# A change to a kernel

A Trainium2 kernel in raw Bass. Each change is traced through the code before it is run; then its result is given, and at the end why.

## The inputs

From the reference program:

~~~python
kernel_name = 'mk_gnn_resnorm_d1_gnn_r16_4ca5b6'
~~~

The reference program's inputs, by name, type and shape:

~~~text
x: float32 [3125, 768]
src: int32 [53125]
dst: int32 [53125]
edge_type_3: int32 [53125]
L0_gnn_W1: float32 [3, 768, 768]
L0_gnn_q1: float32 [768, 4]
L0_gnn_k1: float32 [768, 4]
L0_gnn_b1: float32 [768]
L0_gnn_W2: float32 [3, 768, 768]
L0_gnn_q2: float32 [768, 1]
L0_gnn_k2: float32 [768, 1]
L0_gnn_b2: float32 [768]
~~~

## The kernel

This version passes the check below. Parts that the changes do not touch are left out, as marked.

~~~python
from contextlib import ExitStack
import concourse.bass as bass
from concourse import mybir
F32 = mybir.dt.float32
BF16 = mybir.dt.bfloat16
I32 = mybir.dt.int32
I16 = mybir.dt.int16
ALU = mybir.AluOpType
ACT = mybir.ActivationFunctionType
AX = mybir.AxisListType
P = 128
BIG = 1.0e38
# ... lines 13 to 15 left out
ROOT_GUESS = float(0x5F3759DF)
ROOT_STEPS = 3
def ends_of(sizes):
    return [sum(sizes[:i + 1]) for i in range(len(sizes))]
def rgat_kernel(nc, x, xt, src, dst, etype, W1, w1t, q1, k1, b1, W2, q2, k2, b2, out):
    N, D = x.shape
    E = src.shape[0]
    R = W1.shape[0]
    DC = D // P
    HALF = D // 2
    TN = 125
    NT = N // TN
    assert NT * TN == N and DC * P == D
    ETILES = -(-E // P)
    STEPS = E // P + NT
    RC = 4
    ROWS = STEPS // RC
    RL = RC * P
    assert ROWS * RC == STEPS and ROWS <= P
    EROWS = ETILES // RC
    assert EROWS * RC == ETILES
# ... lines 37 to 42 left out
    assert HCOLS * TN == E and HROUNDS * NT == HCOLS and HROUNDS == R * DC - 1
# ... lines 44 to 46 left out
    GS = 8
    KG = 11
    assert STEPS % GS == 0 and STEPS % (2 * KG) == 0
    U = 5
# ... lines 51 to 53 left out
    assert NT % U == 0 and NT // U >= R + 2 and DC % 3 == 0 and DC % 2 == 0
    PAT = [0, 1, 2, 0, 1]
    HEADS = [q1.shape[1], q2.shape[1]]
    HM = max(HEADS)
    HWS = [D // h + (1 if h > 1 else 2) for h in HEADS]
    ROWW = [h * w for h, w in zip(HEADS, HWS)]
    RW = max(ROWW)
    NQK = 2 * R * HM
    PIECE = D // HM
    UNIT = [(r, h * HALF, HALF) for r in range(R) for h in range(2)]
    UNITS = len(UNIT)
    DBANKS = 6
    FIRST_BANKS = 3
    SOFT, CROSS = 6, 7
    SG = 2 * R
    STAGED = [1 + len(range(i, NT * R, SG)) for i in range(SG)]
# ... lines 70 to 89 stand in the diff
    etab = nc.dram_tensor("edge_table", (ETILES * P, 3), F32, kind="Internal").ap()
    qfill = [nc.dram_tensor(f"q_fill{l}", (STEPS * P + N, R * HEADS[l]), F32, kind="Internal").ap() for l in range(2)]
    ktab = [nc.dram_tensor(f"k_table{l}", (N * R, HEADS[l]), F32, kind="Internal").ap() for l in range(2)]
    xrtab = [nc.dram_tensor(f"xr_table{l}", (N * R, ROWW[l]), F32, kind="Internal").ap() for l in range(2)]
    src_places = nc.dram_tensor("src_places", (ROWS, P), BF16, kind="Internal").ap()
    step_tiles = nc.dram_tensor("step_tiles", (STEPS,), I16, kind="Internal").ap()
# ... lines 96 to 98 left out
    with ctx:
        def sb(name, shape, dt=F32):
            return ctx.enter_context(nc.sbuf_tensor(name, shape, dt))
        def sem(name):
            return ctx.enter_context(nc.semaphore(name))
        banks = ctx.enter_context(nc.psum_tensor("banks", [P, 8, 512], F32))
        bank = [banks[:, i, :] for i in range(8)]
# ... lines 106 to 114 left out
        E_BANK = [SOFT, CROSS, SOFT, CROSS]
        qk_node = sb("qk_node", [P, NT, 2 * R * HM])
        qkw = sb("qkw", [P, DC, 2, HM])
        row_idx = sb("row_idx", [P, STEPS], I32)
        dloc = sb("dloc", [P, STEPS + AHEAD])
        wE = sb("wE", [P, STEPS + AHEAD, HM])
        acc_at = sb("acc_at", [RC, ROWS], I32)
        tile_end = sb("tile_end", [1, NT], I32)
        ev = wE[0:ROWS, 0:RC * P * 3 // HM, :].rearrange("r a b -> r (a b)").rearrange("r (c j a) -> r c j a", c=RC, a=3)
# ... lines 124 to 126 left out
        flag = sb("flag", [R * HM, 8, ROWS + 1])
# ... lines 128 to 131 left out
        iota_n = sb("iota_n", [P, TN])
        start_at = sb("start_at", [P, NT], I32)
        small = sb("small", [P, 512])
        zeros = big[:, 0:STEPS * R * HM]
        qf_raw = big[0:ROWS, 0:RL * R * HM]
        o = RL * R * HM
        qf = big[0:ROWS, o:o + RL * R * HM].rearrange("r (q x) -> r q x", x=RL)
# ... lines 139 to 150 left out
        o += RL * R * HM
        ALPHA_AT = o
        alpha = big[0:ROWS, o:o + HM * RL].rearrange("r (h x) -> r h x", h=HM)
        o += HM * RL
        AMAX_AT = o
        amax = big[0:ROWS, o:o + HM * RL].rearrange("r (h x) -> r h x", h=HM)
        o += HM * RL
        K_AT = o
        k_edge = big[:, o:o + STEPS * HM]
        o += STEPS * HM
# ... lines 161 to 165 left out
        gathered = [[RC * r + c for c in range(RC) for r in range(ROWS - (FOUND[l] if c == RC - 1 else 0))] for l in range(2)]
        def k_at(l, st):
            at = st % RC * ROWS + st // RC
            return k_edge[:, at * HEADS[l]:(at + 1) * HEADS[l]]
        def k_landed(l, c, g):
            return sum(1 for n, st in enumerate(gathered[l]) if st % RC <= c and n // KG % 2 == g)
# ... lines 172 to 178 stand in the diff
                    big[:, ends[1]:ends[2]].rearrange("p (k x) -> p k x", k=2),
                    [big[:, ends[2] + i * FOUND[l]:ends[2] + (i + 1) * FOUND[l]] for i in range(6)], ends[-1])
        lo_t, lo_y, lo_n, lo_p, lo_i, lo_b = (big[0:ROWS, AMAX_AT + D + i * P:AMAX_AT + D + (i + 1) * P] for i in range(6))
        lo_b = lo_b.bitcast(BF16)[:, 0:P]
        key = big[0:ROWS, o:o + RL]
        MASKS_AT = o
        last_only, first_only = key, big[0:ROWS, o + RL:o + 2 * RL]
        assert o + 2 * RL <= ACCW
        gaps = rel[:, 0:AHEAD * TN].rearrange("p (s n) -> p s n", s=AHEAD)
        one_hots = [work[:, sum(WORK) - AHEAD * h * TN:].rearrange("p (s h n) -> p s h n", s=AHEAD, h=h) for h in HEADS]
        hot = work[:, sum(WORK) - AHEAD * (HM + 1) * TN:sum(WORK) - AHEAD * HM * TN].rearrange("p (s n) -> p s n", s=AHEAD)
        assert AHEAD * (HM + 1) * TN <= WORK[2]
        SLOTS = 4
        slots = banks.rearrange("p (s b) x -> p s (b x)", s=SLOTS)
        spare = [(max(RL * R * HM + RL * R, looking_room(1)[-1]), ALPHA_AT), (ALPHA_AT + RL, AMAX_AT),
                 (AMAX_AT + RL, K_AT), (K_AT + STEPS, K_AT + STEPS * HM)]
        early = [big[0:TN, at:at + D] for a, b in spare for at in range(a, b - D + 1, D)]
# ... lines 196 to 203 left out
        tile_of = big[0:1, K_AT:K_AT + STEPS // 2].bitcast(I16)
        assert (2 * U + 1) * D <= WORK[0] and EARLY + U < NT
        def slot_sum(t):
            return slots[0:TN, (t + 1) % SLOTS, :].rearrange("p (b x) -> p b x", b=2)[:, :, 0:ROWW[1] - HALF]
# ... lines 208 to 219 left out
        def w_cols(r, first, n):
            return wsb[:, :, NQK + r * D + first:NQK + r * D + first + n]
        def qk_cols(l):
            n = 2 * R * HEADS[l]
            return wsb[:, :, NQK - n:NQK].rearrange("p c (a r h) -> p c a r h", a=2, r=R)
        def x_room(i):
            at = i * D if (i + 1) * D <= RL * R * HM else AMAX_AT - (ROOMS - i) * D
            assert at + D <= AMAX_AT and AMAX_AT - 2 * D >= o1 + 3 * ORDER_C
            return big[:, at:at + DC * TN]
        def w_slot(i):
            at = (AMAX_AT, K_AT, K_AT + D)[i]
            assert AMAX_AT + D <= K_AT and K_AT + 2 * D <= MASKS_AT
            return big[:, at:at + D]
        def x_slot(k):
            return xring[:, k, :] if k < 3 else ring[:, 2 * k - 1, 0:D]
        def xT_slot(k, rows):
            flat = xT[:, k, :] if k < 3 else xring[:, k, :]
# ... lines 237 to 242 stand in the diff
            _at[0] += n
            assert _at[0] <= 512
            return slice(_at[0] - n, _at[0])
        c_cnt, c_tot = cols(NT + 1), cols(NT + 1)
        c_inc, c_rp, c_y, c_f, c_St, c_cur = (cols(NT) for _ in range(6))
        c_it, c_t125, c_trash = (cols(NT) for _ in range(3))
        c_sio, c_ts, c_is, c_t8, c_tn, c_ta, c_t1 = (cols(RC) for _ in range(7))
        c_ends = cols(2 * R * HM)
        c_last = cols(R * HM)
        c_carry = cols(R * HM)
        c_z = cols(NT * HM)
# ... lines 254 to 269 left out
        shared = {n: sem(n) for n in
                  ("ones_set q_scattered q_loaded k_stored k_ready qend_ready qend_turned qcarry_ready qcarry_turned "
                   "qcarry_taken k_added turned_taken w0_loaded end_ready end_turned carry_ready carry_turned diff_ready e_ready w_ready sums_zeroed "
                   "brow_loaded w_loaded k_turned e_turned S_built flat_copied flat_turned "
                   "q_used places_loaded places_hot looked k_taken k_found").split()}
# ... lines 275 to 295 left out
        def node_sum(l, t):
            return heads(big[0:TN, bass.ds(t * ROWW[l], ROWW[l])], HEADS[l])[:, :, 0:D // HEADS[l]]
        def turns(eng, total, per):
            n = total // per
            with eng.Fori(0, n - 1) as i:
# ... lines 301 to 304 left out
        def _(sp):
# ... lines 306 to 332 left out
            for l in range(2):
# ... lines 334 to 370 left out
                def load_dense(after, tile, k):
                    sp.wait_ge(s["dense_done"], 2 * UNITS + UNITS * (after + 1))
                    sp.dma_start(xT_slot(k, TN).rearrange("p c n -> p (c n)"), xT_place(tile)
                                 ).then_inc(s["drow_loaded"][k], 16)
                def store_dense(n, odd, tile):
                    for r in range(R):
                        slot = R * odd + r
                        sp.wait_ge(s["dense_out"], DBANKS + UNITS * n + 2 * r + 2)
# ... lines 379 to 397 left out
                if l == 0:
                    spread = STEPS // (WT + 4)
                    sp.wait_ge(s["dense_done"], UNITS * (NT + 2))
# ... lines 401 to 405 left out
                else:
                    sp.wait_ge(s["dense_done"], UNITS * (NT + 2))
# ... lines 408 to 423 left out
        def _(pe):
            for l in range(2):
                s = LS[l]
                H = HEADS[l]
                HW = HWS[l]
                W0 = WT if l == 0 else 0
                def x_turn(i, k):
# ... lines 431 to 433 left out
                    for c in range(DC):
                        last = pe.transpose(turned_chunks(PAT[k])[:, c * P:c * P + TN],
                                            tile[0:TN, c * P:(c + 1) * P], ident[0:TN, 0:TN])
                    last.then_inc(s["xT_turned"], 1)
                def products(acc, chunks):
                    for c in range(DC):
                        last = pe.matmul(bank[acc][0:2 * R * H, 0:TN], wsb[:, c, NQK - 2 * R * H:NQK], chunks[:, c, :],
                                         start=(c == 0), stop=(c == DC - 1))
                    last.then_inc(s["qk_done"], 1)
                def w_products(n):
# ... lines 444 to 446 left out
                    for c in range(DC):
                        last = pe.matmul(bank[5 + n % 2][0:P, 0:2 * H], chunks[:, c, :], qkw[:, c, :, :],
                                         start=(c == 0), stop=(c == DC - 1))
                    last.then_inc(s["qk_done"], 1)
# ... lines 451 to 476 left out
                def hist(n):
                    for part in range(3):
                        pe.wait_ge(hot_ready, 3 * n + part + 1)
                        for j in range(HPARTS[part]):
                            last = pe.matmul(bank[7][0:NT, 0:TN], hhi[part][:, j, :], hlo[part][:, j, :],
                                             start=False, stop=False)
                        last.then_inc(hot_used, 1)
# ... lines 484 to 530 left out
                else:
# ... lines 532 to 535 left out
                    x_turns(0, first=True)
                    with pe.Fori(1, NT // U - 1) as i:
# ... lines 538 to 541 left out
                def turn_rows():
# ... lines 543 to 547 left out
                    ends = small[0:ROWS, c_ends]
                    pe.transpose(bank[4][0:RC, 256:256 + ROWS], small[0:ROWS, c_ta], ident[0:ROWS, 0:ROWS])
                    pe.transpose(bank[4][0:R * HM, 384:384 + ROWS], ends[:, 0:R * HM], ident[0:ROWS, 0:ROWS])
                    pe.transpose(bank[5][0:R * HM, 0:ROWS], ends[:, R * HM:2 * R * HM], ident[0:ROWS, 0:ROWS]
# ... lines 552 to 554 left out
                def dense(n, k, between=(), n_early=None):
                    for u, (r, first, n_cols) in enumerate(UNIT):
                        if l == 0 and n_early == 0 and u % 2 == 0:
                            pe.wait_ge(w1_loaded[r], 16 * DC)
                        if n_early == 0:
                            pe.wait_ge(s["dense_out"], DBANKS - FIRST_BANKS + u + 1)
                        elif n_early == 1 and u < FIRST_BANKS:
                            pe.wait_ge(s["dense_out"], DBANKS + FIRST_BANKS + u + 1)
                        else:
                            pe.wait_ge(s["dense_out"], UNITS * n + u + 1)
                        if l == 0 and n_early == 1 and u == FIRST_BANKS:
                            pe.wait_ge(s["turned_taken"], 1)
                        b = u % FIRST_BANKS if n_early == 0 else u
                        for c in range(DC):
                            last = pe.matmul(bank[b][0:TN, 0:n_cols], xT_slot(k, TN)[:, c, :],
                                             w_cols(r, first, n_cols)[:, c, :],
                                             start=(c == 0), stop=(c == DC - 1))
                        last.then_inc(s["dense_done"], 1)
                        if u in between:
                            between[u]()
                def dense_pair(i, between=()):
                    for k in range(2):
                        pe.wait_ge(s["drow_loaded"][k], 16 * (l * PAIRS + i + 1))
                        dense(U + 2 * i + k, k, {u: between[2 * i + k, u] for u in range(UNITS)
# ... lines 579 to 605 stand in the diff
                    pe.transpose(bank[CROSS][0:R * H, 0:ROWS], small[0:ROWS, c_last][:, 0:R * H], ident[0:ROWS, 0:ROWS]
                                 ).then_inc(s["qend_turned"], 1)
                def turn_q_carry():
                    pe.wait_ge(s["qcarry_ready"], l + 1)
# ... lines 610 to 624 stand in the diff
                def turn_k(c):
                    if c > 0:
                        pe.wait_ge(s["k_added"], RC * l + c)
# ... lines 628 to 634 stand in the diff
                    last.then_inc(s["k_turned"], 1)
                def turn_ends():
                    pe.wait_ge(s["end_ready"], l + 1)
                    pe.transpose(bank[SOFT][0:H, 0:ROWS], small[0:ROWS, c_last][:, 0:H], ident[0:ROWS, 0:ROWS])
                    pe.transpose(bank[SOFT][0:H, P:P + ROWS], small[0:ROWS, c_last][:, H:2 * H], ident[0:ROWS, 0:ROWS]
# ... lines 640 to 645 left out
                def turn_e(h):
# ... lines 647 to 649 left out
                    for c in range(RC):
                        last = pe.transpose(bank[E_BANK[h]][:, c * ROWS:(c + 1) * ROWS], amax[:, h, c * P:(c + 1) * P],
                                            ident[0:ROWS, 0:ROWS])
                    last.then_inc(s["e_turned"], 1)
                meets = [lambda c=c: turn_k(c) for c in range(RC)]
                meets += [turn_ends, turn_carry]
                if H > 1:
                    spots = [(18, 2), (18, 3), (18, 4), (18, 5), (19, 2), (19, 3)]
                else:
                    meets.append(lambda: turn_e(0))
                    spots = [(17, 4), (17, 5), (18, 0), (18, 1), (18, 2), (18, 3), (19, 2)]
                pe.sem_inc(s["step_done"], GS)
                for i in range(PAIRS - 2, PAIRS):
                    dense_pair(i, dict(zip(spots, meets)))
                if H > 1:
                    for h in range(H):
                        turn_e(h)
                pe.wait_ge(s["dense_out"], DBANKS + UNITS * NT)
                pe.wait_ge(s["w_ready"], HM + 1 + l)
                if l == 0:
                    HB2 = ROWW[l] // 2
                    with pe.Fori(0, STEPS // GS) as i:
                        for j in range(GS):
# ... lines 673 to 677 left out
                            for half in range(2):
                                for m in range(H // 2):
                                    h = half * (H // 2) + m
                                    last = pe.matmul(bank[2 * slot + half][0:TN, m * HW:(m + 1) * HW],
# ... lines 682 to 684 left out
                            last.then_inc(s["step_done"], 1)
                else:
                    sums = banks.rearrange("p b x -> p (b x)")
# ... lines 688 to 691 left out
                    for st in range(STEPS):
                        at = (tiles % SLOTS) * (512 * 8 // SLOTS)
# ... lines 694 to 696 left out
                        pe.matmul(sums[0:TN, bass.ds(at, HALF)], one_hots[l][:, st % AHEAD, 0, :],
                                  ring[:, st % GS, 0:HALF], start=False, stop=False, skip_group_check=True)
                        if st + 1 < STEPS:
                            tiles = tile_count(st + 1)
                        pe.matmul(sums[0:TN, bass.ds(at + 512, ROWW[l] - HALF)], one_hots[l][:, st % AHEAD, 0, :],
                                  ring[:, st % GS, HALF:ROWW[l]], start=False, stop=False, skip_group_check=True
                                  ).then_inc(s["step_done"], 1)
        @block.scalar
        def _(act):
# ... lines 706 to 708 left out
            for a, arr in enumerate((q1, k1)):
# ... lines 710 to 714 left out
            nc.scalar.copy(lo_numbers, iota_n[0:TN, :]).then_inc(numbers_set, 1)
            act.wait_ge(consts_ready, 2)
            nc.scalar.copy(zeros, small[:, c_zero].to_broadcast([P, STEPS * R * HM])).then_inc(zeros_set, 1)
            for l in range(2):
                s = LS[l]
                H = HEADS[l]
# ... lines 721 to 723 left out
                act.sem_inc(s["dense_out"], DBANKS)
# ... lines 725 to 733 left out
                def exp_hidden(t, k):
                    act.wait_ge(LS[0]["h_ready"], t + 1)
                    gate(LS[0]["u_ready"], t + 1)
                    nc.scalar.activation(heads(ring[0:TN, PAT[k], 0:D], HEADS[0]), node_sum(0, t), ACT.Exp,
# ... lines 738 to 742 left out
                def take_nodes(t):
                    gate(s["flat_turned"], l * NT + t + 2)
                    nc.scalar.copy(qk_node[0:TN, bass.ds(t, 1), 0:2 * R * H].rearrange("p a b -> p (a b)"),
                                   bank[6][0:TN, 256:256 + 2 * R * H]).then_inc(s["qk_copied"], 1)
                def store_k(i):
                    act.wait_ge(s["qk_copied"], 2 + (WT if l == 0 else 0) + U * i + U)
                    for a, b in PARTS:
                        act.dma_start(ktab[l].rearrange("(t p r) h -> p t (r h)", p=TN, r=R)[a:b, bass.ds(U * i, U), :],
                                      qk_node[a:b, bass.ds(U * i, U), R * H:2 * R * H]).then_inc(s["k_stored"], 16)
# ... lines 752 to 755 left out
                def first_nodes(t):
                    gate(s["flat_turned"], t + 2)
                    nc.scalar.copy(qk_node[0:TN, t, 0:2 * R * H], bank[3 + t % 2][0:TN, 0:2 * R * H]).then_inc(s["qk_copied"], 1)
                def x_turns(i, last_turn=False, first=False):
                    for k in range(U):
# ... lines 761 to 767 left out
                        if k > 0 or not first:
                            take_nodes(t - 1)
                        if k == 0 and not first:
# ... lines 771 to 784 left out
                else:
# ... lines 786 to 789 left out
                    x_turns(0, first=True)
                    with act.Fori(1, NT // U - 1) as i:
# ... lines 792 to 795 left out
                if l == 0:
                    nc.scalar.activation(ring[0:TN, 0:SG, 0:ROWW[0]].rearrange("p u (h w) -> p u h w", h=H)[:, :, :, D // H:HW0],
                                         small[0:TN, c_less].unsqueeze(2).unsqueeze(3).to_broadcast([TN, SG, H, HW0 - D // H]),
                                         ACT.Copy, scale=-1.0).then_inc(s["ones_set"], 1)
                act.sem_inc(s["dense_done"], 2 * UNITS)
# ... lines 801 to 803 left out
                def take_dense(n, half, odd, between=(), first_tile=False):
                    for u, (r, first, n_cols) in enumerate(UNIT):
# ... lines 806 to 808 left out
                        act.wait_ge(s["dense_done"], 2 * UNITS + UNITS * n + u + 1)
                        o_ = ring[0:TN, slot, first:first + n_cols]
                        i_ = bank[u % FIRST_BANKS if first_tile else u][0:TN, 0:n_cols]
                        if H > 1:
                            h0, nh = first // PIECE, n_cols // PIECE
                            o_ = heads(ring[0:TN, slot, 0:ROWW[l]], H)[:, h0:h0 + nh, 0:PIECE]
                            i_ = heads(i_, nh)
                        nc.scalar.copy(o_, i_).then_inc(s["dense_out"], 1)
                        if u in between:
                            between[u]()
# ... lines 819 to 825 stand in the diff
                act.wait_ge(places_stored, 16)
                act.wait_ge(s["q_used"], l + 1)
                act.dma_start(looking_room(l)[0], src_places[ROWS - FOUND[l]:ROWS, :].rearrange("r e -> (r e)"
                                                                                             ).partition_broadcast(P)
                              ).then_inc(s["places_loaded"], 16)
                with act.Fori(middle, NT // 2) as i:
# ... lines 832 to 834 left out
                if H > 1:
                    act.wait_ge(s["w_ready"], HM + 1 + l)
                    with act.Fori(0, STEPS // GS) as i:
                        for j in range(GS):
# ... lines 839 to 842 left out
                            for h in range(H):
                                last = nc.scalar.activation(one_hots[l][:, slot, h, :], hot[:, slot, :], ACT.Copy,
                                                            scale=wE[:, bass.ds(st, 1), h:h + 1].rearrange("p a b -> p (a b)"))
                            last.then_inc(s["S_built"], 1)
                if l == 1:
                    act.wait_ge(s["w_ready"], HM + 1 + l)
                    act.sem_inc(s["hot_built"], AHEAD)
                    def distance(st, slot):
                        nc.scalar.activation(gaps[:, slot, :], iota_n[:, :], ACT.Abs, scale=-1.0,
                                             bias=dloc[:, bass.ds(st, 1)]).then_inc(s["gap_set"], 1)
                    distance(0, 0)
                    for i, last_turn in turns(act, STEPS, GS):
# ... lines 855 to 866 left out
        def _(pool):
            chain = [0]
            def link(ins):
                chain[0] += 1
                ins.then_inc(pool_step, 1)
                pool.wait_ge(pool_step, chain[0])
# ... lines 873 to 875 left out
            link(nc.gpsimd.iota(iota_n[:, :], [[1, TN]], base=0, channel_multiplier=0,
# ... lines 877 to 890 left out
            link(nc.gpsimd.iota(small[:, c_trash], [[TN, NT]], base=STEPS * P, channel_multiplier=1,
# ... lines 892 to 908 left out
            for m in range(2):
                pool.dma_start(qfill[m][0:STEPS * P, :].rearrange("(p y) q -> p (y q)", p=P),
                               zeros[:, 0:STEPS * R * HEADS[m]]).then_inc(fills_zeroed, 16)
# ... lines 912 to 916 left out
            def place(i, n):
                first = i * P
# ... lines 919 to 934 left out
                for a, arr in enumerate((src, etype, dst)):
                    then(pool.dma_start(s_int[0:n, a:a + 1], arr[bass.ds(first, n)].rearrange("(p o) -> p o", o=1),
                                        allow_slow_non_contiguous=True), 16)
                then(pool.dma_start(s_rowi[0:n, 0:n], dst[bass.ds(first, n)].partition_broadcast(n)), 16)
                then(nc.gpsimd.tensor_copy(s_row[0:n, 0:n], s_rowi[0:n, 0:n]), 1)
                then(nc.gpsimd.tensor_copy(s_edge[0:n, :], s_int[0:n, :]), 1)
                then(nc.gpsimd.tensor_scalar(s_edge[0:n, 0:1], s_edge[0:n, 0:1], float(R), s_edge[0:n, 1:2],
                                             ALU.mult, ALU.add), 1)
                then(nc.gpsimd.tensor_scalar(s_equal[0:n, :], s_row[0:n, :], s_edge[0:n, 2:3], None, ALU.is_equal), 1)
                then(nc.gpsimd.tensor_tensor(s_count[0:n, :], s_equal[0:n, :], s_before[0:n, :], ALU.mult), 1)
# ... lines 945 to 953 left out
                then(nc.gpsimd.tensor_tensor(s_last[0:n], s_count[0:n, 0:1], s_equal[0:n, 0:1], ALU.subtract), 1)
                then(nc.gpsimd.tensor_scalar(s_last[0:n], s_last[0:n], -1.0, None, ALU.is_equal), 1)
                then(nc.gpsimd.tensor_tensor(s_rank[0:n], s_edge[0:n, 2:3], s_lane[0:n], ALU.subtract), 1)
                then(nc.gpsimd.tensor_tensor(s_rank[0:n], s_rank[0:n], s_last[0:n], ALU.mult), 1)
# ... lines 958 to 961 left out
                assert seen[sort_moved] == TILE_MOVES
                pool.sem_clear(sort_step)
            out_of_order = pool.value_load(small[0:1, c_tot][:, NT:NT + 1].bitcast(I32), min_val=0, max_val=E)
            with pool.If(out_of_order > 0):
# ... lines 966 to 977 left out
                with pool.Fori(0, E // P) as i:
# ... lines 979 to 989 left out
            for l in range(2):
                s = LS[l]
                H = HEADS[l]
                pool.wait_ge(start_ready, 1)
                pool.wait_ge(fills_zeroed, 32)
                for t in range(NT):
                    pool.wait_ge(s["qk_copied"], 2 + (WT if l == 0 else 0) + t + 1)
                    nc.gpsimd.indirect_dma_start(
                        qfill[l], bass.IndirectOffsetOnAxis(ap=start_at[0:TN, t:t + 1], axis=0),
                        qk_node[0:TN, t, 0:R * H], None).then_inc(s["q_scattered"], 16)
                pool.wait_ge(s["k_stored"], 32 * (NT // U) * (l + 1))
                pool.wait_ge(lanes_ready, 1)
                for n, st in enumerate(gathered[l]):
                    m = n // KG
                    if n % KG == 0 and m >= 2:
                        pool.wait_ge(s["k_gathered"][m % 2], 16 * KG * (m // 2))
                    if units_before(l, n) > 0:
                        pool.wait_ge(s["dense_done"], 2 * UNITS + units_before(l, n))
                    nc.gpsimd.indirect_dma_start(
# ... lines 1009 to 1015 stand in the diff
                    pool.wait_ge(s["e_ready"], 1)
                    nc.gpsimd.memset(big[0:TN, MASKS_AT:ACCW], 0.0).then_inc(s["sums_zeroed"], 1)
                    nc.gpsimd.memset(big[0:TN, ALPHA_AT:AMAX_AT], 0.0).then_inc(s["sums_zeroed"], 1)
                else:
                    pool.wait_ge(tiles_stored, 16)
# ... lines 1021 to 1024 left out
                for st in range(STEPS):
# ... lines 1026 to 1030 left out
        def _(dve):
            chain = [0]
            def link(ins):
                chain[0] += 1
                ins.then_inc(dve_step, 1)
                dve.wait_ge(dve_step, chain[0])
# ... lines 1037 to 1039 left out
            def floor(dst_f_, y, as_int):
# ... lines 1041 to 1043 left out
                link(nc.vector.tensor_tensor(dst_f_, dst_f_, y, ALU.subtract))
# ... lines 1045 to 1048 left out
            link(nc.vector.tensor_scalar(d_y, dst_f, 0.5, 1.0 / TN, ALU.add, ALU.mult))
            floor(d_hi, d_y, d_i)
            link(nc.vector.scalar_tensor_tensor(out=d_lo_16, in0=d_hi, scalar=-float(TN), in1=dst_f, op0=ALU.mult, op1=ALU.add))
# ... lines 1052 to 1054 left out
            with dve.Fori(0, HROUNDS) as n_:
                for part in range(3):
                    dve.wait_ge(hot_used, 3 * n_ + part + 1)
                    off, n = n_ * NT + sum(HPARTS[:part]), HPARTS[part]
                    for one_hot, digit, numbers, size in ((hhi[part], d_hi_16, hi_numbers, NT), (hlo[part], d_lo_16, lo_numbers, TN)):
                        last = nc.vector.tensor_tensor(one_hot[:, 0:n, :], numbers.unsqueeze(1).to_broadcast([TN, n, size]),
                                                       digit[:, bass.ds(off, n)].unsqueeze(2).to_broadcast([TN, n, size]),
                                                       ALU.is_equal)
                    last.then_inc(hot_ready, 1)
            dve.wait_ge(edges_loaded, 16 * 8)
            link(nc.vector.scalar_tensor_tensor(out=ev_rows[:, :, 0], in0=rows_i[:, 0, :], scalar=float(R),
                                                in1=rows_i[:, 1, :], op0=ALU.mult, op1=ALU.add))
# ... lines 1067 to 1070 left out
            link(nc.vector.tensor_reduce(small[0:ORDER_P, c_cnt][:, NT:NT + 1], d_falls, AX.X, ALU.add))
# ... lines 1072 to 1083 left out
            link(nc.vector.tensor_tensor_scan(inc, y, tot, 0.0, ALU.mult, ALU.add))
            link(nc.vector.tensor_tensor(inc, inc, tot, ALU.subtract))
            link(nc.vector.tensor_tensor(rp[0:TN], inc[0:TN], rp[0:TN], ALU.add))
            nc.vector.tensor_copy(cur[0:TN], rp[0:TN]).then_inc(cursor_ready, 1)
            link(nc.vector.tensor_scalar(y, inc, 1.0 / P, None, ALU.mult))
# ... lines 1089 to 1118 left out
            ends = small[0:ROWS, c_ends]
            link(nc.vector.tensor_copy(ends[:, 0:NQ], key[:, 0:1].to_broadcast([ROWS, NQ])))
            nc.vector.tensor_copy(ends[:, NQ:2 * NQ], key[:, RL - 1:RL].to_broadcast([ROWS, NQ])).then_inc(rows_ready, 1)
# ... lines 1122 to 1124 left out
            link(nc.vector.tensor_scalar(same[r_, :], pen[r_, 0:RL], -1.0, 1.0, ALU.mult, ALU.add))
            link(nc.vector.tensor_scalar(pen[r_, :], pen[r_, :], -BIG, None, ALU.mult))
# ... lines 1127 to 1130 left out
            link(nc.vector.tensor_scalar(acc_at[:, :], bank[4][0:RC, 256:256 + ROWS], float(ROWW[0]), None, ALU.mult))
            link(nc.vector.tensor_copy(row_idx[:, :].rearrange("p (r c) -> p c r", c=RC),
                                       bank[7][:, 0:STEPS].rearrange("p (c r) -> p c r", c=RC)))
            link(nc.vector.tensor_copy(dloc[:, 0:STEPS].rearrange("p (r c) -> p c r", c=RC),
                                       bank[3][:, 0:STEPS].rearrange("p (c r) -> p c r", c=RC)))
            dve.sem_inc(LS[0]["turned_taken"], 1)
            link(nc.vector.memset(dloc[:, STEPS:], -1.0))
            k0 = flag[:, CARRY, 0:ROWS]
            link(nc.vector.tensor_tensor(flag[:, EQ, 1:ROWS], k0[:, 1:ROWS], flag[:, RUN, 0:ROWS - 1], ALU.is_equal))
            link(nc.vector.tensor_tensor(flag[:, UNI, 0:ROWS], k0, flag[:, RUN, 0:ROWS], ALU.is_equal))
            link(nc.vector.tensor_tensor(flag[:, CONT, 0:ROWS], flag[:, UNI, 0:ROWS], flag[:, EQ, 0:ROWS], ALU.mult))
            link(nc.vector.tensor_tensor(flag[:, CONTPEN_B, 0:ROWS], flag[:, UNI, 0:ROWS], flag[:, EQ, 1:ROWS + 1], ALU.mult))
            for a, b in ((EQPEN, EQ), (CONTPEN, CONT), (CONTPEN_B, CONTPEN_B)):
                link(nc.vector.tensor_scalar(flag[:, a, :], flag[:, b, :], -1.0, BIG, ALU.add, ALU.mult))
            dve.sem_inc(lanes_ready, 1)
            def place_of(edge, t, y, as_int, n, p):
                link(nc.vector.tensor_scalar(y, edge, 0.5, 1.0 / (TN * R), ALU.add, ALU.mult))
                floor(t, y, as_int.bitcast(I32))
                link(nc.vector.scalar_tensor_tensor(out=n, in0=t, scalar=-float(TN * R), in1=edge, op0=ALU.mult, op1=ALU.add))
                link(nc.vector.tensor_scalar(y, n, 0.5, 1.0 / R, ALU.add, ALU.mult))
# ... lines 1151 to 1153 left out
            for l in range(2):
                s = LS[l]
                H = HEADS[l]
                HW = HWS[l]
# ... lines 1158 to 1166 left out
                for q in range(R * H):
                    link(nc.vector.tensor_tensor_scan(qf[:, q, :], same[0:ROWS, :], raw[:, q, :], 0.0, ALU.mult, ALU.add))
# ... lines 1169 to 1171 left out
                link(nc.vector.tensor_tensor_scan(fl[:, RUN, 0:ROWS], fl[:, CONT, 0:ROWS], bank[CROSS][0:R * H, 0:ROWS],
                                                  0.0, ALU.mult, ALU.add))
                link(nc.vector.memset(fl[:, CARRY, 0:1], 0.0))
                nc.vector.tensor_tensor(fl[:, CARRY, 1:ROWS], fl[:, RUN, 0:ROWS - 1], fl[:, EQ, 1:ROWS], ALU.mult
# ... lines 1176 to 1179 left out
                for q in range(R * H):
                    link(nc.vector.tensor_tensor_scan(qf[:, q, :], same[0:ROWS, :], raw[:, q, :], c_in[:, q:q + 1],
                                                      ALU.mult, ALU.add))
                for r in range(R):
                    link(nc.vector.scalar_tensor_tensor(
                        out=qf[:, r * H:(r + 1) * H, :], in0=rel[0:ROWS, :].unsqueeze(1).to_broadcast([ROWS, H, RL]),
                        scalar=float(r), in1=qf[:, r * H:(r + 1) * H, :], op0=ALU.is_equal, op1=ALU.mult))
# ... lines 1187 to 1190 left out
                dve.sem_inc(s["q_used"], 1)
                if l == 0:
                    dve.sem_inc(s["k_taken"], 2)
                places, place_hots, picked, (sel, sel_i, sel_t, sel_y, sel_n, sel_p), _ = looking_room(l)
                found = slice(0, FOUND[l])
# ... lines 1196 to 1207 stand in the diff
                def select_tile(g):
                    n = PER[1]
                    kept = picked[:, g % 2, 0:n * KCOLS].rearrange("p (q x) -> p q x", q=n)
                    at = (RC - 1) * ROWS + ROWS - FOUND[1] + n * g
                    if g >= 2:
                        dve.wait_ge(s["k_found"], BEFORE[1] + g - 1)
                    link(nc.vector.tensor_tensor(kept, iota_n[:, 0:KCOLS].unsqueeze(1).to_broadcast([P, n, KCOLS]),
                                                 sel[:, n * g:n * (g + 1)].unsqueeze(2).to_broadcast([P, n, KCOLS]), ALU.is_equal))
                    dve.wait_ge(s["looked"], BEFORE[1] + g + 1)
                    nc.vector.tensor_tensor(kept, kept, bank[6 + g % 2][:, 0:n * KCOLS].rearrange("p (q x) -> p q x", q=n),
# ... lines 1218 to 1243 stand in the diff
                    dve.wait_ge(qk_loaded, 64)
                    w2_terms = small[:, c_w2].rearrange("p (c a) -> p c a", a=2)
                    product = big[:, AMAX_AT:AMAX_AT + D]
                    def w2_products(r, c):
                        dve.wait_ge(w2_loaded[c % 2], 16 * (DC // 2 * r + c // 2 + 1))
                        for a, row in enumerate((q2_row, k2_row)):
                            dve.wait_ge(w2_used, 4 + 2 * (DC * r + c) + a)
                            nc.vector.tensor_tensor_reduce(product, ring[:, SG + c % 2, 0:D], row, 1.0, 0.0, ALU.mult, ALU.add,
                                                           w2_terms[:, c, a:a + 1]).then_inc(w2_used, 1)
                    for j in range(R * DC + 1):
                        g = j - 2 * LOOKED[0][0]
# ... lines 1255 to 1257 left out
                        if 0 <= g < GROUPS[0]:
# ... lines 1259 to 1263 left out
                        if c == DC - 1:
                            gate(w2_used, 4 + 2 * DC * (r + 1))
                            nc.vector.tensor_scalar(qk_cols(1)[:, :, :, r, 0], w2_terms, 1.0, None, ALU.mult).then_inc(w2_ready, 1)
                            dve.wait_ge(w2_ready, r + 2)
                else:
                    dve.wait_ge(s["places_loaded"], 16 * (l + 1))
                    place_hot(0)
                    for g in range(GROUPS[1]):
# ... lines 1272 to 1275 left out
                for c in range(RC):
                    q_ = slice(c * P, (c + 1) * P)
# ... lines 1278 to 1282 left out
                    link(nc.vector.scalar_tensor_tensor(out=al[:, :, q_], in0=al[:, :, q_], scalar=SLOPE, in1=al[:, :, q_],
                                                        op0=ALU.mult, op1=ALU.max))
# ... lines 1285 to 1306 left out
                for side, only in enumerate((first_only, last_only)):
# ... lines 1308 to 1310 left out
                nc.vector.tensor_tensor(al, al, amax[:, 0:H, :], ALU.subtract).then_inc(s["diff_ready"], 1)
                for h in range(H):
                    dve.wait_ge(s["e_turned"], HM * l + h + 1)
                    link(nc.vector.tensor_copy(wE[:, 0:STEPS, h].rearrange("p (r c) -> p c r", c=RC),
                                               bank[E_BANK[h]][:, 0:STEPS].rearrange("p (c r) -> p c r", c=RC)))
# ... lines 1316 to 1322 left out
                if l == 0:
                    nc.vector.memset(big[0:TN, AMAX_AT:K_AT], 0.0).then_inc(s["sums_zeroed"], 1)
                    dve.sem_inc(s["sum_added"], AHEAD)
                    dve.wait_ge(s["dense_done"], UNITS * (NT + 2))
# ... lines 1327 to 1333 left out
                    with dve.Fori(0, STEPS // GS) as i:
                        for j in range(GS):
                            st = GS * i + j
                            one_hot(st + AHEAD, j % AHEAD)
                            at = dve.value_load(acc_at[j % RC:j % RC + 1, bass.ds(i * (GS // RC) + j // RC, 1)],
# ... lines 1339 to 1344 left out
                    dve.wait_ge(s["sum_added"], AHEAD + STEPS)
# ... lines 1346 to 1352 left out
                    def divide(t, add):
                        for h in range(H):
                            u = node_sum(l, t)[:, h, :]
                            last = nc.vector.scalar_tensor_tensor(out=u, in0=u, scalar=z[:, bass.ds(t * H + h, 1)],
# ... lines 1357 to 1372 left out
                else:
# ... lines 1374 to 1384 left out
                    dve.wait_ge(s["dense_out"], DBANKS + UNITS * NT)
# ... lines 1386 to 1389 left out
                    for t in range(NT):
                        ps = slot_sum(t)
                        dve.wait_ge(s["step_done"], dve.value_load(tile_end[0:1, t:t + 1], min_val=1, max_val=STEPS) + GS)
# ... lines 1393 to 1418 left out
def kernel(**inputs):
# ... lines 1420 to 1432 left out
    shape = inputs["x"].shape
# ... lines 1434 to 1437 left out
~~~

## The check

Each version is built for the chip and then run in the instruction-level simulator with its race detector on. The run must end, and the outputs must be finite and agree with the reference within bounds. A version can fail by a data race, a semaphore race, a deadlock, NaN or inf, wrong values, a read of memory that it has not written, or a refusal by the build. The simulator fills memory that was never written with NaN and refuses most reads of bytes that still belong to an earlier tile. The race detector takes semaphore waits and drains, with what follows from them, as order. Queue order serves between TensorE's matmuls and transposes, except in the row-tile case below; on another engine it does not order a compute instruction's write after an earlier compute instruction's read, whatever the distance. It also counts as data races, when nothing orders them, two engines on one PSUM bank and 32-partition quadrant, reads included; two matmuls from different row tiles of one tiling mode into one bank and quadrant; and two Pool instructions in which different Q7 cores both read or both write the same 16 partitions, the cores being counted from each operand's start partition. A wait on an engine's compute instruction covers its earlier compute instructions. Most reads of SBUF or PSUM bytes last written under another tensor's name are refused, padding included.

## Change 1, to the kernel above

~~~diff
--- before.py
+++ after.py
@@ -70,20 +70,20 @@
     PAIRS = (NT - U) // 2
     ROOMS = 2 * U
     WSLOTS = 3
-    LOOKED = [range(3, 8), range(0, 8)]
-    PER = [3, 6]
+    LOOKED = [range(1, 8), range(0, 8)]
+    PER = [4, 6]
     GROUPS = [2 * len(n) for n in LOOKED]
     FOUND = [n * g for n, g in zip(PER, GROUPS)]
-    BEFORE = [0, FOUND[0]]
+    BEFORE = [0, GROUPS[0]]
+    LOOK_UNITS = [[1, 2, 3, 4], [0, 1, 2, 3, 4, 5]]
     KCOLS = NT * R
-    PACE = 2
-    BURST = 16
+    BURST = [18, 16]
+    LEAD = [8, 1]
     def units_before(l, n):
-        if l == 0:
-            return 5 * n // 16 - 1 if n % PACE == 0 else 0
-        return UNITS * n // BURST - 1 if n % BURST == 0 else 0
-    assert all(units_before(l, n) <= UNITS * (NT - 3) for l in range(2) for n in range(STEPS - FOUND[l]))
-    assert max(FOUND) <= ROWS and KCOLS * HM <= 512 and KCOLS * PER[1] <= 512 and PER[1] == UNITS
+        return LEAD[l] + UNITS * n // BURST[l] if n and n % BURST[l] == 0 else 0
+    assert all(units_before(l, n) <= UNITS * (NT - 2) for l in range(2) for n in range(STEPS - FOUND[l]))
+    assert max(FOUND) <= ROWS and KCOLS * PER[1] <= 512 and PER[1] == UNITS
+    assert HALF + NT * HM <= 512 and KCOLS * HM <= 512 and PER[0] == 4 and DBANKS == 2 * R
     assert HEADS[1] == 1 and HEADS[0] == HM and UNITS % DBANKS == 0 and UNITS == 2 * R
     assert U + 2 * PAIRS == NT and PAIRS == R * DC // 2 + 1
     LAYERS = [(W1, q1, k1, b1), (W2, q2, k2, b2)]
@@ -172,7 +172,7 @@
         def k_found_at(l, q):
             return RC * (ROWS - FOUND[l] + q) + RC - 1
         def looking_room(l):
-            ends = ends_of([FOUND[l] * P // 2, 2 * PER[l] * P, 2 * KCOLS * max(HEADS[l], PER[l] * l), 6 * FOUND[l]])
+            ends = ends_of([FOUND[l] * P // 2, 2 * PER[l] * P, 2 * KCOLS * (PER[1] if l else HM), 6 * FOUND[l]])
             assert ends[-1] <= RL * R * HM * (l + 1)
             return (big[:, 0:ends[0]].bitcast(BF16),
                     big[0:TN, ends[0]:ends[1]].rearrange("p (k q e) -> p k q e", k=2, q=PER[l]),
@@ -237,6 +237,10 @@
             return flat[:, 0:DC * rows].rearrange("p (c n) -> p c n", c=DC)
         def flat_qk(l, k):
             return ring[0:2 * R * HEADS[l], 6, k % 2 * P:k % 2 * P + TN]
+        def found_places(m):
+            if m < 2:
+                return bank[6 + m][:, 0:KCOLS * HM].rearrange("p (r t h) -> p r t h", r=R, h=HM)
+            return banks[:, R * (m - 2):R * (m - 1), HALF:HALF + NT * HM].rearrange("p r (t h) -> p r t h", h=HM)
         def turned_chunks(pair):
             return banks[:, 2 * pair:2 * pair + 2, :].rearrange("p b x -> p (b x)")[:, 0:DC * P]
         def cols(n, _at=[0]):
@@ -579,27 +583,23 @@
                                                  if between and (2 * i + k, u) in between})
                 place_hots = looking_room(l)[1]
                 def look_up(i, k, m):
-                    q = PER[0] * (2 * (i - LOOKED[0][0]) + k) + m
-                    b = 6 + (PER[0] * k + m) % 2
-                    pe.wait_ge(s["places_hot"], 2 * (i - LOOKED[0][0]) + k + 1)
-                    pe.wait_ge(s["k_taken"], q + 1)
-                    pe.matmul(bank[b][:, 0:KCOLS * H], place_hots[:, k, m, :], qk_node[0:TN, :, R * H:2 * R * H],
-                              start=True, stop=True).then_inc(s["looked"], 1)
-                def look_up_in_tile(i, k, m):
-                    g = 2 * (i - LOOKED[1][0]) + k
+                    g = 2 * (i - LOOKED[l][0]) + k
                     if m == 0:
-                        pe.wait_ge(s["places_hot"], GROUPS[0] + g + 1)
-                        pe.wait_ge(s["k_taken"], BEFORE[1] + g + 1)
-                    last = pe.matmul(bank[6 + k][:, m * KCOLS:(m + 1) * KCOLS], place_hots[:, k, m, :],
-                                     qk_node[0:TN, :, R:2 * R], start=True, stop=True)
-                    if m == PER[1] - 1:
+                        pe.wait_ge(s["places_hot"], BEFORE[l] + g + 1)
+                        pe.wait_ge(s["k_taken"], BEFORE[l] + g + (1 if l == 1 else 2))
+                    if l == 1:
+                        last = pe.matmul(bank[6 + k][:, m * KCOLS:(m + 1) * KCOLS], place_hots[:, k, m, :],
+                                         qk_node[0:TN, :, R:2 * R], start=True, stop=True)
+                    else:
+                        for r in range(R):
+                            last = pe.matmul(found_places(m)[:, r, :, :], place_hots[:, k, m, :],
+                                             qk_node[0:TN, :, (R + r) * H:(R + r + 1) * H], start=True, stop=True)
+                    if m == PER[l] - 1:
                         last.then_inc(s["looked"], 1)
                 def looking_pair(i):
                     for k in range(2):
                         pe.wait_ge(s["drow_loaded"][k], 16 * (l * PAIRS + i + 1))
-                        step = UNITS // PER[l]
-                        look = look_up if l == 0 else look_up_in_tile
-                        dense(U + 2 * i + k, k, {step * (m + 1) - 1: lambda m=m: look(i, k, m) for m in range(PER[l])})
+                        dense(U + 2 * i + k, k, {u: lambda m=m: look_up(i, k, m) for m, u in enumerate(LOOK_UNITS[l])})
                 def turn_q_ends():
                     pe.wait_ge(s["turned_taken"], 1)
                     pe.wait_ge(s["qend_ready"], l + 1)
@@ -610,15 +610,14 @@
                     pe.transpose(bank[CROSS][0:ROWS, 0:R * H], flag[0:R * H, CARRY, 0:ROWS], ident[0:R * H, 0:R * H]
                                  ).then_inc(s["qcarry_turned"], 1)
                 for k in range(U):
-                    meets_q = {0: {2: turn_rows}} if l == 0 else {1: {5: turn_q_ends}, 2: {0: turn_q_carry}}
-                    dense(k, k, meets_q.get(k, ()), k)
-                if l == 0:
-                    turn_q_ends()
-                    turn_q_carry()
+                    if l == 0:
+                        meets = {0: {2: turn_rows}, 3: {2: turn_q_ends, 3: turn_q_carry}}
+                    else:
+                        meets = {1: {5: turn_q_ends}, 2: {0: turn_q_carry}}
+                    dense(k, k, meets.get(k, ()), k)
                 pe.wait_ge(s["qcarry_taken"], l + 1)
-                if l == 0:
-                    with pe.Fori(0, LOOKED[0][0]) as i:
-                        dense_pair(i)
+                for i in range(LOOKED[l][0]):
+                    dense_pair(i)
                 pe.wait_ge(s["qk_copied"], 2 + W0 + NT)
                 with pe.Fori(LOOKED[l][0], PAIRS - 2) as i:
                     looking_pair(i)
@@ -628,7 +627,7 @@
                     for g in range(2):
                         pe.wait_ge(s["k_gathered"][g], 16 * k_landed(l, c, g))
                     if c == 0:
-                        pe.wait_ge(s["k_found"], FOUND[0] + GROUPS[1] * l)
+                        pe.wait_ge(s["k_found"], BEFORE[l] + GROUPS[l])
                     k_lanes = k_edge[:, 0:STEPS * H].rearrange("p (c r h) -> p c h r", c=RC, h=H)
                     for h in range(H):
                         last = pe.transpose(bank[SOFT][0:ROWS, h * P:(h + 1) * P], k_lanes[:, c, h, :], ident[:, :])
@@ -819,7 +818,7 @@
                 act.wait_ge(s["ones_set"], l + 1)
                 take_dense(0, 0, 0, first_tile=True)
                 take_dense(1, 0, 1)
-                middle = LOOKED[0][0] + 1 if l == 0 else 2
+                middle = 3 - l
                 with act.Fori(1, middle) as i:
                     for k in range(2):
                         take_dense(2 * i + k, i, k)
@@ -1009,7 +1008,7 @@
                         k_at(l, st), None, ktab[l],
                         bass.IndirectOffsetOnAxis(ap=row_idx[:, st:st + 1], axis=0)).then_inc(s["k_gathered"][m % 2], 16)
                 if l == 0:
-                    pool.wait_ge(s["k_found"], FOUND[0])
+                    pool.wait_ge(s["k_found"], GROUPS[0])
                     nc.gpsimd.memset(big[0:TN, 0:ALPHA_AT], 0.0).then_inc(s["sums_zeroed"], 1)
                     pool.wait_ge(s["k_added"], RC)
                     nc.gpsimd.memset(big[0:TN, K_AT:MASKS_AT], 0.0).then_inc(s["sums_zeroed"], 1)
@@ -1196,12 +1195,14 @@
                 edge_rows = row_idx.rearrange("p (r c) -> p c r", c=RC)[:, RC - 1, ROWS - FOUND[l]:ROWS]
                 link(nc.vector.tensor_copy(sel[:, found], edge_rows))
                 place_of(sel[:, found], sel_t[:, found], sel_y[:, found], sel_i[:, found], sel_n[:, found], sel_p[:, found])
-                link(nc.vector.tensor_tensor(sel_t[:, found], sel_t[:, found], sel_p[:, found], ALU.subtract))
-                link(nc.vector.scalar_tensor_tensor(out=sel[:, found], in0=sel_t[:, found], scalar=float(R), in1=sel_n[:, found],
+                link(nc.vector.scalar_tensor_tensor(out=sel_n[:, found], in0=sel_p[:, found], scalar=-float(R),
+                                                    in1=sel_n[:, found], op0=ALU.mult, op1=ALU.add))
+                a, b, c = (sel_n, float(NT), sel_t) if l == 0 else (sel_t, float(R), sel_n)
+                link(nc.vector.scalar_tensor_tensor(out=sel[:, found], in0=a[:, found], scalar=b, in1=c[:, found],
                                                     op0=ALU.mult, op1=ALU.add))
                 def place_hot(g):
                     if g >= 2:
-                        dve.wait_ge(s["looked"], PER[0] * (g - 1) if l == 0 else BEFORE[1] + g - 1)
+                        dve.wait_ge(s["looked"], BEFORE[l] + g - 1)
                     nc.vector.tensor_scalar(place_hots[:, g % 2, 0:PER[l], :].rearrange("p q e -> p (q e)"),
                                             places[0:TN, PER[l] * g * P:PER[l] * (g + 1) * P], small[0:TN, c_lane], None,
                                             ALU.is_equal).then_inc(s["places_hot"], 1)
@@ -1218,26 +1219,33 @@
                                             ALU.mult).then_inc(s["k_taken"], 1)
                     dve.wait_ge(s["k_taken"], BEFORE[1] + g + 3)
                     nc.vector.tensor_reduce(k_edge[:, at:at + n], kept, AX.X, ALU.add).then_inc(s["k_found"], 1)
-                def select(q):
-                    kept = picked[:, q % 2, 0:KCOLS * H].rearrange("p (x h) -> p x h", h=H)
-                    dve.wait_ge(s["looked"], q + 1)
-                    if q >= 2:
-                        dve.wait_ge(s["k_found"], q - 1)
-                    nc.vector.scalar_tensor_tensor(
-                        out=kept, in0=iota_n[:, 0:KCOLS].unsqueeze(2).to_broadcast([P, KCOLS, H]), scalar=sel[:, q:q + 1],
-                        in1=bank[6 + q % 2][:, 0:KCOLS * H].rearrange("p (x h) -> p x h", h=H), op0=ALU.is_equal, op1=ALU.mult
-                    ).then_inc(s["k_taken"], 1)
-                    dve.wait_ge(s["k_taken"], q + 3)
-                    nc.vector.tensor_reduce(k_at(l, k_found_at(l, q)), kept.rearrange("p x h -> p h x"), AX.X, ALU.add
-                                            ).then_inc(s["k_found"], 1)
+                def select(g):
+                    dve.wait_ge(s["looked"], g + 1)
+                    for m in range(PER[0]):
+                        q = PER[0] * g + m
+                        kept = picked[:, m % 2, 0:KCOLS * H]
+                        if m == 1:
+                            dve.wait_ge(s["k_found"], g)
+                        taken = nc.vector.scalar_tensor_tensor(
+                            out=kept.rearrange("p (r t h) -> p r t h", r=R, h=H),
+                            in0=iota_n[:, 0:KCOLS].rearrange("p (r t) -> p r t", r=R).unsqueeze(3).to_broadcast([P, R, NT, H]),
+                            scalar=sel[:, q:q + 1], in1=found_places(m), op0=ALU.is_equal, op1=ALU.mult)
+                        summed_k = lambda: nc.vector.tensor_reduce(
+                            k_at(0, k_found_at(0, q)), kept.rearrange("p (x h) -> p h x", h=H), AX.X, ALU.add)
+                        if m < PER[0] - 1:
+                            link(taken)
+                            link(summed_k())
+                        else:
+                            taken.then_inc(s["k_taken"], 1)
+                            dve.wait_ge(s["k_taken"], g + 3)
+                            summed_k().then_inc(s["k_found"], 1)
                 def find(g):
                     if g + 1 < GROUPS[l]:
                         place_hot(g + 1)
                     if l == 1:
                         select_tile(g)
                     else:
-                        for m in range(PER[0]):
-                            select(PER[0] * g + m)
+                        select(g)
                 if l == 0:
                     dve.sem_inc(w2_used, 4)
                     dve.sem_inc(w2_ready, 1)
~~~

### Trace

1. Hunks in diff order.
 - Constants: `LOOKED[0]` is now range(1,8), `PER[0]` 4, `BEFORE` counts groups, `LOOK_UNITS`/`BURST`/`LEAD` are new, gather pacing altered.
 - `looking_room`: size of `picked`.
 - `found_places(m)`: banks 6 and 7 for m<2, banks 0..5 from column `HALF` for m=2,3.
 - PE `look_up`: three matmuls per place in layer 0, with `places_hot`, `k_taken` and `looked` counted per group.
 - PE: the q turns move into tile 3, and the plain pairs run in a Python loop.
 - `turn_k` and Pool: `k_found` counts.
 - ACT: `middle`.
 - DVE: `sel` arithmetic, the `place_hot` wait, and `select` per group.

2. Sizes. `PER[1] == UNITS == 2 * R` gives R=3, UNITS=6. `HROUNDS == R*DC-1` and the layout asserts fit DC=6, D=768, HALF=384, PAIRS=10, NT=25. The example below takes HM=4, which satisfies `KCOLS * HM <= 512` (75*4=300) and `HALF + NT * HM` = 484. With E = 17*25*125 = 53125, STEPS=415+25=440, ROWS=110. GROUPS=[14,16], FOUND=[56,96], BEFORE=[0,14].

3. Does `looking_room(0)` fit? 56*64=3584, +1024=4608, +600=5208, +336=5544, against 512*12=6144. It fits. Layer 1 ends at 6144+1536+900+576=9156, the same as before, so `spare` does not move.

4. Does pacing ask Pool for too much? For l=0 the last multiple of 18 below 384 is 378, giving 8+126=134, at most 6*23=138. For l=1 the last multiple of 16 below 344 is 336, giving 1+126=127. Both satisfy the assert, and the PE reaches those counts without needing later gathers: `turn_k` is attached only in the last pairs (tile 23 onward, for its spots (18,2)). Closed.

5. Do the layer 0 counters agree? `k_taken` starts at 2. Group g needs g+2 on PE: g=0 passes, g=1 needs 3, which is group 0's last `taken`. DVE waits g+3 after its own increment: 3 for g=0, 16 for g=13. `looked` gains one per group: DVE waits g+1, `place_hot(g)` waits g-1, which frees slot g%2. `k_found` ends at 14, as both Pool and `turn_k` expect. Layer 1 starts at `k_taken`=16; PE wants 15, 16, 17 for g=0,1,2, and `select_tile` wants 17 after its first. These agree.

6. Is the selected index right? In row t*TN*R + n, n = lane*R + r, so `sel_n` becomes n-R*p = r. Layer 0 forms r*25+t, matching `(r t h)`; layer 1 forms t*3+r, matching `qk_node` order. Correct. In `select`, `picked[0]` is reused after linked reductions; `picked[1]` at m=1 waits `k_found` >= g, the previous group's end. Closed.

7. Can the early q turns hang? Tile 3 issues `turn_q_ends` after unit 2 and `turn_q_carry` after unit 3. ACT takes tiles 0..5 before waiting on `q_used`; DVE needs the turned data for that. The load of q in SP is among the left-out lines, so nothing printed forms a cycle. PE reaches tile 5 after `qcarry_taken`, and ACT can then take tiles 4 and 5 and issue the places load, before PE needs `places_hot` in tile 7.

8. Shapes of the new operands. A matmul output `found_places(m)[:, r, :, :]` holds 100 columns in one bank. The DVE operand spans three banks with free pattern r, t, h; the Trainium skill says trn2 can read several PSUM banks in one instruction. One PSUM input and one SBUF input is legal.

9. Does a lookup's `start=True` in bank 0 spoil a dense sum? Lookups run between units, when no group is open, and the next dense unit starts with `start=(c == 0)`. Only bits are cleared, not data, so columns 0:384 keep their values.

10. Who else uses banks 0..5 then? The Trainium skill's PSUM page makes the unit of conflict a bank and 32-partition quadrant, disjoint columns included. Trace tile n=7 (i=1, k=0, g=0). Unit 0 writes bank 0, columns 0:384, then increments `dense_done`; ACT copies `bank[0][0:TN, 0:384]`. `LOOK_UNITS[0][2]` is 3, so after unit 3 PE issues m=2, writing bank 0, columns 384:484, on all 128 partitions. What does PE know of ACT's copy? Unit 3 waited `dense_out` >= 6*7+4=46. `DBANKS` seeds 6, so 40 copies are certain: tiles 0..5 (36) and units 0..3 of tile 6. The copy of tile 7's unit 0 needs count 43 plus the seed, 49. The lookup at m=2 has no wait. The m=0 waits are on `places_hot` 1 and `k_taken` 2, both from DVE, and neither follows ACT's copy of tile 7. So a PE write and an ACT read share bank 0, unordered.

11. m=3 after unit 4 is the same: it writes banks 3, 4, 5 with `dense_out` >= 47, which covers 41 copies, while bank 5's copy for tile 6 is the 42nd and bank 3's for tile 7 the 46th. Neither is covered.

12. The DVE side. `select(0)` waits `looked` 1 and reads banks 0..2 for m=2 and 3..5 for m=3. PE next issues unit 5 into bank 5 and tile 8 unit 0 into bank 0, waiting only on `dense_out`; the `k_taken` wait comes after tile 8's unit 1. ACT also reads these banks for tile 7's outputs, and before `select(0)` DVE waits on nothing that follows those reads. The omitted waits in `take_dense` precede ACT's own copies and cannot make PE's lookup wait for them.

13. Ranking. Arithmetic, space and counters close. The new use of the tail of banks 0..5 leaves PE against ACT, DVE against ACT and PE against DVE unordered from the first looking tile, independent of values. The forecast is a PSUM bank conflict reported as a data race in layer 0.

Verdict before the run: it fails with a data race (chance of passing: 4 in 100).

### Result

The version failed with a data race.

~~~text
PsumBankConflict: PSUM bank conflict (core 0): PE WRITE(banks) and the earlier Activation READ(banks) both use PSUM bank 0, partitions 0-31, and nothing orders them: the earlier instruction is Activation instruction #128 and engine PE is only synchronized with Activation instructions through #125.
Prior Instruction I-16668 : ACT TensorCopy wait:S[dense_done_0]>=R[Activation_tmp_16665] out=[dt.float32@ring_set+2316:[[6176, 125], [193, 2], [1, 192]]] in=[dt.float32@banks_set:[[4096, 125], [1, 384]]]  update:S[dense_out_0]++1
Current Instruction I-2591 :  PE Matmult out=[dt.float32@banks_set+384:[[4096, 128], [1, 100]]] in=[dt.float32@qk_node_set+12:[[600, 125], [24, 25], [1, 4]], dt.float32@big_set+3840:[[19300, 125], [1, 128]]] start_tensor_calc=True stop_tensor_calc=True tile_size=(128, 128) tile_position=(0, 0) 
~~~

## Trying a fix

Step 10 found this: I-2591 is the `m=2` lookup at `banks_set+384`; I-16668, Activation #128, copies bank 0, while PE knows only #125. A repair must free banks 0..5; banks 6 and 7 serve twice per group, with `looked` and `k_taken` counting halves.

~~~diff
--- before.py
+++ after.py
@@ -76,4 +76,5 @@
     FOUND = [n * g for n, g in zip(PER, GROUPS)]
     BEFORE = [0, GROUPS[0]]
+    LOOKS_BEFORE = [0, 2 * GROUPS[0]]
     LOOK_UNITS = [[1, 2, 3, 4], [0, 1, 2, 3, 4, 5]]
     KCOLS = NT * R
@@ -239,7 +240,5 @@
             return ring[0:2 * R * HEADS[l], 6, k % 2 * P:k % 2 * P + TN]
         def found_places(m):
-            if m < 2:
-                return bank[6 + m][:, 0:KCOLS * HM].rearrange("p (r t h) -> p r t h", r=R, h=HM)
-            return banks[:, R * (m - 2):R * (m - 1), HALF:HALF + NT * HM].rearrange("p r (t h) -> p r t h", h=HM)
+            return bank[6 + m % 2][:, 0:KCOLS * HM].rearrange("p (r t h) -> p r t h", r=R, h=HM)
         def turned_chunks(pair):
             return banks[:, 2 * pair:2 * pair + 2, :].rearrange("p b x -> p (b x)")[:, 0:DC * P]
@@ -587,5 +586,7 @@
                     if m == 0:
                         pe.wait_ge(s["places_hot"], BEFORE[l] + g + 1)
-                        pe.wait_ge(s["k_taken"], BEFORE[l] + g + (1 if l == 1 else 2))
+                        pe.wait_ge(s["k_taken"], LOOKS_BEFORE[1] + g + 1 if l == 1 else 2 * g + 2)
+                    if l == 0 and m == 2:
+                        pe.wait_ge(s["k_taken"], 2 * g + 3)
                     if l == 1:
                         last = pe.matmul(bank[6 + k][:, m * KCOLS:(m + 1) * KCOLS], place_hots[:, k, m, :],
@@ -595,5 +596,5 @@
                             last = pe.matmul(found_places(m)[:, r, :, :], place_hots[:, k, m, :],
                                              qk_node[0:TN, :, (R + r) * H:(R + r + 1) * H], start=True, stop=True)
-                    if m == PER[l] - 1:
+                    if m == PER[l] - 1 or (l == 0 and m == 1):
                         last.then_inc(s["looked"], 1)
                 def looking_pair(i):
@@ -1203,5 +1204,5 @@
                 def place_hot(g):
                     if g >= 2:
-                        dve.wait_ge(s["looked"], BEFORE[l] + g - 1)
+                        dve.wait_ge(s["looked"], LOOKS_BEFORE[l] + (2 - l) * (g - 1))
                     nc.vector.tensor_scalar(place_hots[:, g % 2, 0:PER[l], :].rearrange("p q e -> p (q e)"),
                                             places[0:TN, PER[l] * g * P:PER[l] * (g + 1) * P], small[0:TN, c_lane], None,
@@ -1215,12 +1216,13 @@
                     link(nc.vector.tensor_tensor(kept, iota_n[:, 0:KCOLS].unsqueeze(1).to_broadcast([P, n, KCOLS]),
                                                  sel[:, n * g:n * (g + 1)].unsqueeze(2).to_broadcast([P, n, KCOLS]), ALU.is_equal))
-                    dve.wait_ge(s["looked"], BEFORE[1] + g + 1)
+                    dve.wait_ge(s["looked"], LOOKS_BEFORE[1] + g + 1)
                     nc.vector.tensor_tensor(kept, kept, bank[6 + g % 2][:, 0:n * KCOLS].rearrange("p (q x) -> p q x", q=n),
                                             ALU.mult).then_inc(s["k_taken"], 1)
-                    dve.wait_ge(s["k_taken"], BEFORE[1] + g + 3)
+                    dve.wait_ge(s["k_taken"], LOOKS_BEFORE[1] + g + 3)
                     nc.vector.tensor_reduce(k_edge[:, at:at + n], kept, AX.X, ALU.add).then_inc(s["k_found"], 1)
                 def select(g):
-                    dve.wait_ge(s["looked"], g + 1)
                     for m in range(PER[0]):
+                        if m % 2 == 0:
+                            dve.wait_ge(s["looked"], 2 * g + m // 2 + 1)
                         q = PER[0] * g + m
                         kept = picked[:, m % 2, 0:KCOLS * H]
@@ -1235,8 +1237,10 @@
                         if m < PER[0] - 1:
                             link(taken)
+                            if m == 1:
+                                dve.sem_inc(s["k_taken"], 1)
                             link(summed_k())
                         else:
                             taken.then_inc(s["k_taken"], 1)
-                            dve.wait_ge(s["k_taken"], g + 3)
+                            dve.wait_ge(s["k_taken"], 2 * g + 4)
                             summed_k().then_inc(s["k_found"], 1)
                 def find(g):
~~~

Lookups leave banks 0..5 to the dense sums. PE waits `k_taken` 2g+3 before reusing banks 6 and 7, and 2g+2 before each group; DVE waits `looked` 2g+1 and 2g+2. Layer 0 ends at `looked` 28 and `k_taken` 30, and layer 1 counts on from there. No semaphore is added. The remaining risks are a deadlock through the left-out order of the `w2` loads, since DVE must take a half within the tile, and a hidden later fault. Chance of passing: 82 in 100.

The patched version passed the check.

The run confirms the order in layer 0 and the recounted `looked` and `k_taken` in both layers; no chip ran it. It cures the fault by freeing the dense banks, and gives up the change's use of their tails and its single handshake per group. The patch's note says that a repair must free banks 0..5, which is too strong: waits that cover ACT's copies before the lookups, and DVE's reads before the next dense units, would also order the accesses. The wait at `m == 2` covers both places, more than bank 6 alone needs. `HALF + NT * HM <= 512` in an assert is now idle and could go.

## Why change 1 failed

The rule comes from the Trainium skill's PSUM page: two engines on one bank and 32-partition quadrant need an order, even at disjoint columns. Before the change, lookups used only banks 6 and 7, which dense units leave alone, and `k_taken` guarded each reuse.

A chip is exposed too: the PSUM page reports `PSUM_COLLISION` and wrong read data when such accesses overlap. Whether these overlap in time is not run.

The trace in hindsight. The forecast was right, and by the real cause; step 10 decided it.

Step 1 is false in calling `BURST` new: it existed as `BURST = 16` and became a list, while `LOOK_UNITS` and `LEAD` are new. Nothing later rests on that. Step 4 is false in "`turn_k` is attached only in the last pairs (tile 23 onward": layer 1's first spot is (17, 4), tile 22. Its conclusion stands, since 137 products precede that spot and the last paced gather needs 127. Step 12 is false in "waiting only on `dense_out`": before tile 8, `looking_pair` also waits on `drow_loaded[1]`. That semaphore counts a load of SP, and no printed line makes that load follow DVE's reads of banks 0..5, so the step's conclusion stands on the printed lines.

The message's strides confirm R=3, NT=25 and HM=4, the last of which step 2 took as an example. Step 7 rested partly on left-out SP lines; the patched version keeps the q turns in tile 3 and ran to the end. The further pairs of steps 11 and 12 were not reported by a run; the patched version has none of them, since its lookups stay in banks 6 and 7.

To carry over. When a matmul result moves into unused columns of PSUM banks that another engine is draining, count which of that engine's copies the preceding semaphore wait covers; disjoint columns do not separate two engines in one bank and quadrant.
